# Gated cross-attention followed by a routed mixture-of-experts feed-forward block

A Trainium2 kernel in raw Bass, and a series of changes to it. Each change is traced through the code, then its result is given.

The kernel keeps the activations of all batches in `x1` and runs two phases on them, attention over `B` batches of two halves each and then an expert layer over `NBLK` blocks of `HALF` rows. Each compute engine has its own instruction stream, written as turns of `unit` in attention and of `item` in the expert phase, where work for a coming half or block is interleaved with the current one. In the expert phase nine experts per block pass through `gate_up`, `silu`, `product`, `hidden_hi`, `hidden_lo` and `down`, while transposes, routing and gate weights of the next block share the single PSUM bank `PM`. Matrix products use high and low parts of their operands, and PSUM banks and SBUF slots are reused in rotation. All order between engines and loads comes from counting semaphores such as `t_ps`, `misc_free`, `h_done`, `hl_done` and `w_in`.

## The inputs

The reference program's inputs, by name, type and shape:

~~~text
x: float32 [4, 1024, 256]
ctx_1024: float32 [4, 154, 256]
g_xattn: float32 [1]
g_ffn: float32 [1]
L0_xattn_Wk: float32 [256, 256]
L0_xattn_Wv: float32 [256, 256]
L0_xattn_Wq: float32 [256, 256]
L0_xattn_Wo: float32 [256, 256]
L0_xattn_p_params: float32 [16, 9]
L0_ffn_gate_w: float32 [8, 256]
L0_ffn_correction_bias: float32 [8]
L0_ffn_Wg: float32 [8, 256, 128]
L0_ffn_Wu: float32 [8, 256, 128]
L0_ffn_Wd: float32 [8, 128, 256]
L0_ffn_Wg_s: float32 [256, 128]
L0_ffn_Wu_s: float32 [256, 128]
L0_ffn_Wd_s: float32 [128, 256]
~~~

## The kernel

This version passes the check below. Parts that the changes do not touch are left out, as marked.

~~~python
from contextlib import ExitStack
import concourse.bass as bass
import numpy as np
from concourse import mybir
F32 = mybir.dt.float32
F32R = mybir.dt.float32r
ALU = mybir.AluOpType
ACT = mybir.ActivationFunctionType
AX_X = mybir.AxisListType.X
P = 128
B, S, D = 4, 1024, 256
KL = 154
K1 = KL - P
KPAD = 160
H, HD = 16, 16
DIST = 4
E, I = 8, 128
NT = S // P
C = D // P
HALF = 512
NSTK = H // 2
PAIR = 2 * KL
SW = PAIR + 2 * DIST
NG = H // 4
SCALE = HD ** -0.5
EPS = 1e-5
NEG = -1e30
NE1 = E + 1
ROUTE_SCALE = 2.5
CONST = {}
# ... lines 31 to 36 left out
NKEPT = CONST["ident"][0]
NCONST = _at
# ... lines 39 to 64 left out
def attention(nc, outer, ctx, x1, tg, t):
    def sb(name, shape, dt=F32, where=ctx):
        return where.enter_context(nc.sbuf_tensor(name, shape, dt))
    def sem(name):
        return outer.enter_context(nc.semaphore(name))
    TU = NT // 2
# ... lines 71 to 84 left out
    def con(name, p0=0, p1=P):
        lo, hi = CONST[name]
        return cst[p0:p1, lo:hi]
# ... lines 88 to 108 left out
    den_d = nc.dram_tensor("den_d", (4, NG * HALF), F32).ap()
    rden_d = nc.dram_tensor("rden_d", (4, NG * HALF), F32).ap()
    W = [ctx.enter_context(nc.psum_tensor(f"work{i}", [P, HALF], F32)) for i in range(2)]
    SM = ctx.enter_context(nc.psum_tensor("smax", [P, 2, HALF], F32))
    STP = ctx.enter_context(nc.psum_tensor("sT", [P, 2, HALF], F32))
    ST = [STP[:, i, :] for i in range(2)]
    M_START = (SM, STP)
    OT = [ctx.enter_context(nc.psum_tensor(f"oT{i}", [P, HALF], F32)) for i in range(2)]
    x_in, w_in, c_in = [sem(f"x_in{i}") for i in range(B)], sem("w_in"), sem("ctx_in")
    const_set, pool_set, wq_set, rel_set = sem("const_set"), sem("pool_set"), sem("wq_set"), sem("rel_set")
    rel_step = sem("rel_step")
    waited = sem("waited")
    g_set = sem("g_set")
    stat_s, mv_s, veps_s, rstd_s, xn_s = sem("stat"), sem("mv"), sem("veps"), sem("rstd"), sem("xn")
    xT_ps, xT_hi, work_free = sem("xT_ps"), sem("xT_hi"), sem("work_free")
    k_ps, kp_s, kh_s, kl_s, v_ps = sem("k_ps"), sem("kp"), sem("k_hi"), sem("k_lo"), sem("v_ps")
# ... lines 125 to 133 left out
    NI = 20
    NW0, NWORK = 13, 18
    X_USE, V_USE, Q_USE, K_USE, M_USE, Y_USE = (0, 11), 2, (3, 13), 5, (8, 15), (9, 16)
    K_PARTS = (range(0, 3), range(3, 6), range(6, 8))
    K_STEP, K_READ = (12, 13, 13, 14, 15, 16, 17, 17), (14, 17, 18)
    M0, NM = 3, TU * NSTK // 2
    def m_tile(h, p):
        return (0, 2, 1, 3)[p // NG] if h == 0 else TU + p // NG
    def m_stacks(p):
        s = 2 * (0, 2, 1, 3)[p % NG]
        return slice(s, s + 2)
    def body(unit, b, first=False, last=False):
        unit(b, 0, not first, not last)
        unit(b, 1, True, not last)
    def batches(eng, unit):
        body(unit, 0, first=True)
        with eng.Fori(0, B - 2) as k:
            body(unit, k + 1)
        body(unit, B - 1, last=True)
# ... lines 153 to 155 left out
        eng.wait_ge(exp_s, NI * 2 * B)
    def raw_done(eng):
        eng.wait_ge(raw_s, NG * 2 * B)
    def residual_done(eng):
        eng.wait_ge(work_free, NW0 + NWORK * B + Y_USE[0] + 2)
    def sync(sp, load_weights):
        sp.dma_start(x1[:, 0:NT, :], t["x"][0]).then_inc(x_in[0], 16)
        for dst, src in ((cst[:], t["cst"][:, 0:NKEPT]), (raw[:, 1, 0:2 * P], t["cst"][:, NKEPT:NKEPT + 2 * P]),
                         (rel[:], t["rel"]), (gates[:], t["gates"]),
                         (raw[:, 0, :], t["wq"].rearrange("p c d -> p (c d)")), (wk[:], t["wk"]), (wv[:], t["wv"]),
                         (wo[:], t["wo"])):
            sp.dma_start(dst, src).then_inc(w_in, 16)
        sp.dma_start(ctxb[:], t["ctx"][0]).then_inc(c_in, 16)
        sp.wait_ge(w_in, 8 * 16)
        for i in range(1, B):
            sp.dma_start(x1[:, i * NT:(i + 1) * NT, :], t["x"][i]).then_inc(x_in[i], 16)
        def q_stack(h, part):
            n = slice(h * HALF, (h + 1) * HALF)
            for r, src in enumerate((qh, ql, qh)):
                for i in (2 * part, 2 * part + 1):
                    sp.dma_start(qs[32 * r:32 * r + 32, i::4, n].bitcast(F32),
                                 src[32 * i:32 * i + 32, :, :].bitcast(F32)).then_inc(qs_in[h][part], 16)
        def k_stack(g):
            sp.dma_start(ks[0:96, 2 * g:2 * g + 2, :].bitcast(F32), km[:, 2 * g:2 * g + 2, 0:PAIR].bitcast(F32))\
# ... lines 180 to 185 left out
        def divisors(u):
            sp.wait_ge(raw_s, NG * (u + 1))
            sp.dma_start(den_d.rearrange("j (g n) -> j g n", g=NG), raw[HD::32, :, :]).then_inc(den_out, 16)
            sp.wait_ge(den_out, 16 * (u + 1))
            sp.dma_start(dent[:], den_d.rearrange("j (p n) -> (j p) n", p=32)).then_inc(den_in, 16)
            for j in range(4):
                sp.dma_start(raw[32 * j + HD:32 * j + 32, 0:2, :], raw[32 * j:32 * j + HD, 2:4, :]).then_inc(shift_in, 16)
            sp.wait_ge(rden_s, u + 1)
            sp.dma_start(rden_d.rearrange("j (p n) -> (j p) n", p=32), dent[:]).then_inc(rden_out, 16)
# ... lines 195 to 200 left out
        def unit(b, h, carry, ahead):
# ... lines 202 to 222 left out
            if h == 0 and not ahead:
                for part in range(2):
                    sp.wait_ge(qs_in[1][part], 16 * 6 * B)
                load_weights()
            if h == 0:
# ... lines 228 to 243 left out
        divisors(2 * B - 1)
    def gpsimd(pool):
        nc.gpsimd.memset(va[:], 0.0).then_inc(pool_set, 1)
        nc.gpsimd.memset(vb[:], 0.0).then_inc(pool_set, 1)
        nc.gpsimd.memset(tp[:], 0.0).then_inc(pool_set, 1)
        nc.gpsimd.memset(k2[:].bitcast(F32), 0.0).then_inc(pool_set, 1)
        pool.wait_ge(w_in, 8 * 16)
        def rstd_of(u):
            pool.wait_ge(mv_s, TU * (u + 1))
            nc.gpsimd.tensor_tensor(veps[:], mv[:, :, 1], con("eps"), ALU.add).then_inc(veps_s, 1)
            pool.wait_ge(veps_s, u + 1)
            nc.gpsimd.tensor_tensor(rstd[:], veps[:], con("mhalf"), ALU.pow).then_inc(rstd_s, 1)
        def short_chunk(b):
            pool.wait_ge(kl_s, 2 * (b + 1))
            pool.nop().then_inc(waited, 1)
            for par in range(2):
                src = km[:, par::2, 0:PAIR].rearrange("p s (j k) -> p s j k", j=2)[:, :, :, P:KL]
                dst = k2[0:96, par::2, :].rearrange("p s (q k) -> p s q k", q=4)[:, :, 2 * par:2 * par + 2, 0:K1]
                nc.gpsimd.tensor_copy(dst, src).then_inc(k2_s, 1)
        def values(use):
            pool.wait_ge(work_free, use + 1)
            pool.nop().then_inc(waited, 1)
            nc.gpsimd.tensor_copy(va[:, :, 0:HD], vs[:, 0:D].rearrange("p (h d) -> p h d", h=H)).then_inc(v_s, 1)
            strip = con("strip").unsqueeze(1).unsqueeze(3).broadcast_to([P, NG, 4, HD])
# ... lines 268 to 270 left out
        def near(b, start):
            for i, (dt, band, width) in enumerate(((d0, "band0", P), (d1, "band1", 32))):
                n = 6 * b + 3 * i
                pool.wait_ge(sx_s, 8 * b + 4 * (i + 1))
                if i == 0 and not start:
                    pool.wait_ge(sadd_s, 4 * b)
                if not (i == 0 and start):
                    pool.wait_ge(d_s, 3 * b + i)
                pool.nop().then_inc(waited, 1)
                src = sx[:, i, :, PAIR:SW].rearrange("p s (j d) -> p s j d", j=2)
                nc.gpsimd.tensor_copy(relc[:].rearrange("p (s j) d -> p s j d", j=2), src).then_inc(relc_s, 1)
                pool.wait_ge(relc_s, 2 * b + i + 1)
                rot = con("rot").rearrange("p (r d) -> p r d", r=4).unsqueeze(1).broadcast_to([P, H, 4, DIST])
                nc.gpsimd.tensor_tensor(rotc[:], relc[:].unsqueeze(2).broadcast_to([P, H, 4, DIST]), rot,
                                        ALU.mult).then_inc(rel_step, 1)
                pool.wait_ge(rel_step, n + 1)
                nc.gpsimd.tensor_tensor(rotc[:, :, :, 0:2], rotc[:, :, :, 0:2], rotc[:, :, :, 2:4],
                                        ALU.add).then_inc(rel_step, 1)
                pool.wait_ge(rel_step, n + 2)
                nc.gpsimd.tensor_tensor(relr[:], rotc[:, :, :, 0], rotc[:, :, :, 1], ALU.add).then_inc(rel_step, 1)
                pool.wait_ge(rel_step, n + 3)
                nc.gpsimd.tensor_tensor(
                    dt[:].rearrange("p h (a r) -> p h a r", r=4),
                    relr[:].unsqueeze(2).broadcast_to([P, H, width // 4, 4]),
                    con(band).rearrange("p (a r) -> p a r", r=4).unsqueeze(1).broadcast_to([P, H, width // 4, 4]),
                    ALU.mult).then_inc(d_s, 1)
            pool.wait_ge(d_s, 3 * b + 2)
            nc.gpsimd.tensor_tensor(d1[:], d1[:], con("causal1").unsqueeze(1).broadcast_to([P, H, 32]),
                                    ALU.add).then_inc(d_s, 1)
        def unit(b, h, carry, ahead):
            u = 2 * b + h
            if ahead:
                rstd_of(u + 2)
            if carry and h == 0:
                pool.wait_ge(pv_ps, NG * u)
                values(NW0 + NWORK * (b - 1) + V_USE)
            if h == 1 and ahead:
                near(b + 1, False)
                pool.wait_ge(st_ps, NI * (u + 1))
                short_chunk(b + 1)
        rstd_of(0)
        rstd_of(1)
        short_chunk(0)
        values(7)
        near(0, True)
        batches(pool, unit)
    def scalar(act):
        act.wait_ge(w_in, 8 * 16)
        nc.scalar.activation(tg[:], gates[:], ACT.Tanh).then_inc(g_set, 1)
        nc.scalar.copy(idr[:], raw[:, 1, 0:P]).then_inc(const_set, 1)
        nc.scalar.mul(wqh[:], wq, SCALE).then_inc(wq_set, 1)
        def constants_late():
            nc.scalar.copy(cmask[:], raw[:, 1, P:2 * P]).then_inc(const_set, 1)
            act.wait_ge(rel_set, 3)
            for r, src in enumerate((relh, relh, rell)):
# ... lines 326 to 328 left out
        def selectors():
# ... lines 330 to 334 left out
            nc.scalar.copy(ks[96:128, :, :].rearrange("p s (j k) -> p s j k", j=2),
                           con("head", 96, 128).rearrange("p (s j) -> p s j", j=2).unsqueeze(3)
                           .broadcast_to([32, NSTK, 2, KL])).then_inc(const_set, 1)
        def x_hi(u, use):
            for c in range(C):
                act.wait_ge(xT_ps, 2 * u + c + 1)
                nc.scalar.copy(xth[:, c, :], W[(use + c) % 2][:]).then_inc(xT_hi, 1)
        def k_hi(b, start):
            act.wait_ge(kp_s, 3 * (b + 1))
            if not start:
                act.wait_ge(sm_ps, 2 * NM * b)
                act.wait_ge(k2_s, 2 * b)
                for g in range(NG):
# ... lines 348 to 350 left out
        def q_out(u, use, chunks=range(C)):
            for c in chunks:
                act.wait_ge(q_ps, 2 * u + c + 1)
                nc.scalar.copy(qh[:, c, :], W[(use + c) % 2][:]).then_inc(q_hi, 1)
        def near(b, p, bank=SM):
            act.wait_ge(sm_ps, 2 * NM * b + p + 1)
            nc.scalar.copy(sx[:, m_tile(0, p), m_stacks(p), :], bank[:, :, 0:SW]).then_inc(sx_s, 1)
# ... lines 358 to 362 left out
        def unit(b, h, carry, ahead):
            u = 2 * b + h
            for i in range(NI):
# ... lines 366 to 375 left out
                if i == 11 and ahead:
                    for part in range(2):
                        act.wait_ge(qs_in[1 - h][part], 16 * 6 * (b + h + 1))
                if i in (11, 13) and ahead:
                    q_out(u + 2, NW0 + Q_USE[h], ((i - 11) // 2,))
# ... lines 381 to 389 left out
        x_hi(0, 0)
        q_out(0, 2)
        constants_late()
        k_hi(0, True)
        x_hi(1, 8)
        selectors()
        for part in range(2):
            act.wait_ge(qs_in[0][part], 16 * 6)
        q_out(1, 10)
        for p in range(NM):
            if m_tile(0, p) < 2:
                near(0, p, M_START[p % 2])
        batches(act, unit)
        raw_out(2 * B - 1, 3)
    def vector(dve):
        dve.wait_ge(pool_set, 4)
        nc.vector.memset(va[:, :, HD:HD + 1], 1.0)
        for j in range(4):
            last_one = nc.vector.memset(vb[32 * j:32 * j + K1, :, j, HD:HD + 1], 1.0)
        last_one.then_inc(pool_set, 1)
        def norm_stats(b, h):
            u = 2 * b + h
            for i in range(TU):
                nc.vector.bn_stats(stats[:, i, :], x1[:, b * NT + TU * h + i, :]).then_inc(stat_s, 1)
            dve.wait_ge(stat_s, TU * (u + 1))
            dve.nop().then_inc(waited, 1)
            for i in range(TU):
                nc.vector.bn_aggr(mv[:, i, :], stats[:, i, :]).then_inc(mv_s, 1)
        def normalised(b, h, start=False):
            u = 2 * b + h
            dve.wait_ge(rstd_s, u + 1)
            if not start:
                dve.wait_ge(xT_ps, 2 * u)
            for i in range(TU):
                nc.vector.tensor_scalar(xn[:, i, :], x1[:, b * NT + TU * h + i, :], mv[:, i, 0:1], rstd[:, i:i + 1],
                                        ALU.subtract, ALU.mult).then_inc(xn_s, 1)
        def x_lo(u, use):
            for c in range(C):
                dve.wait_ge(xT_hi, 2 * u + c + 1)
                nc.vector.tensor_tensor(xtl[:, c, :], W[(use + c) % 2][:], xth[:, c, :], ALU.subtract)\
                    .then_inc(work_free, 1)
        def q_lo(u, use, chunks=range(C)):
            for c in chunks:
                dve.wait_ge(q_hi, 2 * u + c + 1)
                nc.vector.tensor_tensor(ql[:, c, :], W[(use + c) % 2][:], qh[:, c, :], ALU.subtract)\
                    .then_inc(work_free, 1)
        def k_in(b, use, part):
            stk = K_PARTS[part]
            dve.wait_ge(k_ps, 3 * b + part + 1)
            nc.vector.tensor_scalar(kp[:, stk.start:stk.stop, :],
                                    W[use % 2][0:96, 0:len(stk) * KL].rearrange("p (s k) -> p s k", s=len(stk)),
                                    rel[0:96, 2 * DIST:], None, ALU.add).then_inc(kp_s, 1)
            dve.wait_ge(kp_s, 3 * b + part + 1)
            nc.vector.nop().then_inc(work_free, 1)
        def v_in(b, use, start):
            dve.wait_ge(v_ps, b + 1)
            if not start:
                dve.wait_ge(v_s, 2 * b)
            nc.vector.tensor_copy(vs[:], W[use % 2][:, 0:D + 64]).then_inc(work_free, 1)
        def k_lo(b):
            for j in range(2):
                lo = km[64:96, :, j * KL:(j + 1) * KL]
                dve.wait_ge(kh_s, 2 * b + j + 1)
                nc.vector.scalar_tensor_tensor(lo, kp[64:96, :, :], con("odd", 64, 96)[:, j:j + 1], lo,
                                               ALU.mult, ALU.subtract).then_inc(kl_s, 1)
        def maximum(b, h, p, bank=SM):
            dve.wait_ge(sm_ps, NM * (2 * b + h) + p + 1)
            stk = m_stacks(p)
            nc.vector.reduce_max(mx[:, m_tile(h, p), 2 * stk.start:2 * stk.stop].rearrange("p (s j) -> p s j", s=2),
                                 bank[:, :, 0:PAIR].rearrange("p s (j k) -> p s j k", j=2), AX_X).then_inc(mx_s, 1)
# ... lines 460 to 463 left out
        def tile0(b, part):
            keys = sx[:, 0, :, 0:PAIR].rearrange("p s (j k) -> p s j k", j=2)[:, :, :, 0:P]
            if part == 0:
                dve.wait_ge(d_s, 3 * b + 1)
                nc.vector.tensor_tensor(keys, keys, by_stack(d0[:]), ALU.add).then_inc(sadd_s, 1)
            elif part == 1:
                dve.wait_ge(sadd_s, 4 * b + 1)
                nc.vector.reduce_max(mx[:, 0, :], keys, AX_X).then_inc(sadd_s, 1)
            else:
                dve.wait_ge(sadd_s, 4 * b + 2)
                nc.vector.tensor_tensor(keys, keys, over(mx[:, 0, :], P), ALU.subtract).then_inc(sub_s, 1)
# ... lines 475 to 507 left out
        def reciprocals(u):
            dve.wait_ge(den_in, 16 * (u + 1))
            nc.vector.reciprocal(dent[:], dent[:]).then_inc(rden_s, 1)
        def divide(u, groups=range(2)):
            dve.wait_ge(rden_in, 128 * (u + 1))
            dve.wait_ge(shift_in, 64 * (u + 1))
            for g in groups:
                nc.vector.tensor_tensor(at[:, g, :], raw[:, g, :], at[:, g, :], ALU.mult).then_inc(at_s, 1)
        def residual(b, h, pr, use):
            dve.wait_ge(y_ps, 2 * (2 * b + h) + pr + 1)
            tile = b * NT + TU * h + 2 * pr
            xs = x1[:, bass.ds(tile, 2), :]
            nc.vector.scalar_tensor_tensor(xs, W[use % 2][:].rearrange("p (t d) -> p t d", t=2), tg[:, 0:1], xs,
                                           ALU.mult, ALU.add).then_inc(work_free, 1)
# ... lines 522 to 524 left out
        def unit(b, h, carry, ahead):
# ... lines 526 to 528 left out
            for i in range(NI):
                p = i - M0
                if 0 <= p < NM and (h == 0 or (ahead and m_tile(mh, p) >= 2)):
                    maximum(mb, mh, p)
                if i == 0 and ahead:
                    norm_stats(b + 1, h)
                if i == 3 and ahead:
                    normalised(b + 1, h)
                if i == 6 and ahead:
                    x_lo(u + 2, NW0 + X_USE[h])
                if i in K_READ and ahead and h == 0:
                    part = K_READ.index(i)
                    k_in(b + 1, NW0 + K_USE + part, part)
                if i == 10 and ahead and h == 0:
                    v_in(b + 1, NW0 + V_USE, False)
                if i == 9 and carry:
                    reciprocals(u - 1)
                if i in (12, 14) and carry:
                    divide(u - 1, ((i - 12) // 2,))
                if diagonal and i in (10, 11, 12):
                    tile0(b + 1, i - 10)
                if i in (11, 13) and ahead:
                    q_lo(u + 2, NW0 + Q_USE[h], ((i - 11) // 2,))
                if i == 12 and not ahead:
                    unused(M_USE[h] - X_USE[h], b, X_USE[h])
                if i == 18:
                    if h == 0 or ahead:
# ... lines 556 to 566 left out
                        k_lo(b + 1)
                    if carry:
                        for pr in range(2):
                            residual(b - 1 + h, 1 - h, pr, NW0 + Y_USE[h] + pr)
                    else:
                        unused(2, b, Y_USE[h])
        dve.wait_ge(x_in[0], 16)
        norm_stats(0, 0)
        dve.wait_ge(w_in, 8 * 16)
        dve.wait_ge(wq_set, 1)
        nc.vector.scalar_tensor_tensor(wql[:], wq, SCALE, wqh[:], ALU.mult, ALU.subtract).then_inc(wq_set, 1)
        nc.vector.tensor_scalar(reld[:], rel[:, DIST:2 * DIST], rel[:, 2 * DIST:], None, ALU.subtract)\
            .then_inc(rel_set, 1)
        dve.wait_ge(rel_set, 1)
        for j in range(2):
            nc.vector.tensor_scalar(relm[:, j, :], reld[:], con("odd")[:, j:j + 1], None, ALU.mult)
            last_one = nc.vector.tensor_scalar(relh[:, j, :], reld[:], con("odd")[:, j:j + 1], None, ALU.mult)
        last_one.then_inc(rel_set, 1)
        dve.wait_ge(rel_set, 2)
        nc.vector.tensor_tensor(rell[:], relm[:], relh[:], ALU.subtract).then_inc(rel_set, 1)
        normalised(0, 0, start=True)
        x_lo(0, 0)
        norm_stats(0, 1)
        q_lo(0, 2)
        normalised(0, 1)
        for part in range(3):
            k_in(0, 4 + part, part)
        v_in(0, 7, True)
        k_lo(0)
        x_lo(1, 8)
        q_lo(1, 10)
        for p in range(NM):
            if m_tile(0, p) >= 2:
                maximum(0, 0, p, M_START[p % 2])
            if p == 8:
                for part in range(3):
                    tile0(0, part)
        minus_max(0, 0, start=True)
        max_out(0, 0, 12, start=True)
        for part in range(3):
            tile1(0, part)
        for i in range(1, B):
            dve.wait_ge(x_in[i], 16)
        dve.wait_ge(g_set, 1)
        batches(dve, unit)
        def last_residual():
            unused(Y_USE[0], B, 0)
            for pr in range(2):
                residual(B - 1, 1, pr, NW0 + Y_USE[0] + pr)
        return lambda: reciprocals(2 * B - 1), lambda: divide(2 * B - 1), last_residual
    def tensor(pe):
        pe.wait_ge(w_in, 8 * 16)
        pe.wait_ge(wq_set, 2)
        ident = idr[:].bitcast(F32)
        pe.wait_ge(const_set, 1)
        def work(b, use):
            pe.wait_ge(work_free, NW0 + NWORK * b + use - 1)
            return W[(NW0 + use) % 2]
        START = NWORK - NW0
        def transposes(u, b, use, chunks=range(C)):
            for c in chunks:
                if not (isinstance(u, int) and u == 0):
                    pe.wait_ge(work_free, NW0 + NWORK * b + use + c - 1)
                w = W[(NW0 + use + c) % 2]
                pe.wait_ge(xn_s, TU * (u + 1))
                for j in range(TU):
                    last_one = nc.tensor.transpose(w[:, j * P:(j + 1) * P], xn[:, j, c * P:(c + 1) * P], ident)
                last_one.then_inc(xT_ps, 1)
# ... lines 635 to 756 left out
        def project(b, h, pr, use_b, use):
# ... lines 758 to 764 left out
            last_one.then_inc(y_ps, 1)
        def unit(b, h, carry, ahead):
            u = 2 * b + h
            start = h == 0 and not carry
# ... lines 769 to 786 left out
                        max_T(b + h, 1 - h, b, M_USE[h])
                    if carry:
                        for pr in range(2):
                            project(b - 1 + h, 1 - h, pr, b, Y_USE[h] + pr)
        transposes(0, -1, START)
        queries(-1, START, START + 2)
        keys(0, -1, START + 4)
        values_in(0, -1, START + 7)
        transposes(1, -1, START + 8)
        queries(-1, START + 8, START + 10)
        pe.wait_ge(pool_set, 5)
        pe.wait_ge(const_set, 5)
        for p in range(NM):
            if p in (0, 2):
                pe.wait_ge(qs_in[0][p // 2], 16 * 6)
            if p == 0:
                pe.wait_ge(kl_s, 2)
            if 2 <= p < 6:
                pe.wait_ge(sx_s, p - 1)
            elif 6 <= p < 10:
# ... lines 807 to 822 left out
def experts(nc, ctx, x1, tg, t, out, attend):
    (attend_sync, attend_gpsimd, attend_scalar, attend_vector, attend_tensor, scores_done, exp_done, raw_done,
     residual_done) = attend
    def sb(name, shape, dt=F32):
        return ctx.enter_context(nc.sbuf_tensor(name, shape, dt))
    def sem(name):
        return ctx.enter_context(nc.semaphore(name))
    TB = HALF // P
    NBLK = B * S // HALF
    NR = 2 * E + 1
    XW = 2 * C * I + D
    wx = sb("wx", [P, NE1, XW])
    cst = sb("cst2", [P, NCONST])
    def con(name, p0=0, p1=P):
        lo, hi = CONST[name]
        return cst[p0:p1, lo:hi]
# ... lines 839 to 861 left out
    R = 3
    sg = sb("sg", [P, R, HALF])
    hh, hl = sb("hh", [P, R, HALF], F32R), sb("hl", [P, R, HALF], F32R)
    def bank(name):
        return ctx.enter_context(nc.psum_tensor(name, [P, HALF], F32))
    PY = [bank("py0"), bank("py1")]
    PG = [bank("pg0"), bank("pg1")]
    PM, PC = bank("pm"), bank("pc")
    PU = [bank("pu0"), bank("pu1")]
# ... lines 871 to 881 left out
    RG = 2
    PER = 2 * NE1
    NROUTE = 20
    LAST = NBLK // 2 - 1
    def turns(eng, item):
        item(0, 0, False)
        item(0, 1, False)
        with eng.Fori(0, LAST) as k:
            for i in range(2, PER + 2):
                item(k, i, False)
        for i in range(2, PER):
            item(LAST, i, True)
    def place(k, i, last):
        return 2 * k + i // NE1, i % NE1, not (last and i >= NE1)
    @block.sync
    def _(sp):
        def load_weights():
            for dst, src in ((cst[:], t["cst"]), (bias[:], t["bias"]), (gw[:], t["gw"])):
                sp.dma_start(dst, src).then_inc(c_in, 16)
            for e in range(NE1):
                sp.dma_start(wx[:, e, :], t["wx"][:, e, :]).then_inc(w_in[e], 16)
        attend_sync(sp, load_weights)
        with sp.Fori(0, NBLK) as n:
            sp.wait_ge(fin_s, 2 * (n + 1))
            sp.nop().then_inc(waited, 1)
            sp.dma_start(out[n], x1[:, bass.ds(n * TB, TB), :]).then_inc(out_s, 16)
        sp.wait_ge(out_s, 16 * NBLK)
    @block.gpsimd
    def _(pool):
        attend_gpsimd(pool)
        scores_done(pool)
        nc.gpsimd.memset(gst[:].bitcast(F32), 0.0).then_inc(gst_s, 1)
        nc.gpsimd.memset(cwc[:], 1.0).then_inc(gst_s, 1)
        pool.sem_inc(hl_done, R)
        pool.wait_ge(c_in, 3 * 16)
        def rstd_of(n):
            pool.wait_ge(mv_s, TB * (n + 1))
            nc.gpsimd.tensor_tensor(veps[:], mv[:, :, 1], con("eps"), ALU.add).then_inc(veps_s, 1)
            pool.wait_ge(veps_s, n + 1)
            nc.gpsimd.tensor_tensor(rstd[:], veps[:], con("mhalf"), ALU.pow).then_inc(rstd_s, 1)
        def hidden_lo(k, i):
            m = PER * k + i
            pool.wait_ge(hh_s, m + 1)
            pool.wait_ge(hid_free, m + 1)
            nc.gpsimd.tensor_tensor(hl[:, i % R, :], sg[:, i % R, :], hh[:, i % R, :], ALU.subtract).then_inc(hl_done, 1)
        def item(k, i, last):
            n, e, ahead = place(k, i, last)
            hidden_lo(k, i)
            if ahead and e == 0:
                rstd_of(n + 1)
        rstd_of(0)
        turns(pool, item)
    @block.scalar
    def _(act):
        attend_scalar(act)
        scores_done(act)
        act.sem_inc(misc_free, 1)
        act.wait_ge(c_in, 3 * 16)
        nc.scalar.copy(gwh[:], gw[:]).then_inc(tab_s, 1)
        nc.scalar.copy(selr[:], cst[0:NR, CONST["expert"][0]:CONST["expert"][1]].unsqueeze(2)
                       .broadcast_to([NR, NE1, P])).then_inc(tab_s, 1)
        def x_hi(n, slot, chunks=range(C)):
            if not (isinstance(n, int) and n == 0):
                act.wait_ge(gu_ps, 1 + NE1 * (n - 1))
            for c in chunks:
                act.wait_ge(t_ps, 2 * n + c + 1)
                nc.scalar.copy(xh[:, slot, c, :], PM[:]).then_inc(t_hi, 1)
        def scores(n):
            act.wait_ge(lg_ps, n + 1)
            act.wait_ge(route, NROUTE * n)
            nc.scalar.activation(sc[:], PM[:, 0:TB * E].rearrange("p (t e) -> p t e", t=TB), ACT.Sigmoid)\
                .then_inc(sc_s, 1)
        def silu(k, i):
            m = PER * k + i
            act.wait_ge(gu_ps, 1 + m + 1)
            act.wait_ge(hl_done, m + 1)
            nc.scalar.activation(sg[:, i % R, :], PG[i % RG][:], ACT.Silu).then_inc(sg_s, 1)
        def hidden_hi(k, i):
            m = PER * k + i
            act.wait_ge(h_done, m + R + 1)
            act.wait_ge(hid_free, m + 1)
            nc.scalar.copy(hh[:, i % R, :], sg[:, i % R, :]).then_inc(hh_s, 1)
        def item(k, i, last):
            n, e, ahead = place(k, i, last)
            if not (last and i == PER - 1):
                silu(k, i + 1)
            hidden_hi(k, i)
            if ahead and e in (2, 3):
                x_hi(n + 1, (i // NE1 + 1) % 2, (e - 2,))
            if ahead and e == 5:
                scores(n + 1)
        for e in range(NE1):
            if e == 1:
                x_hi(0, 0)
            act.wait_ge(w_in[e], 16)
            nc.scalar.copy(wxh[:, e, :], wx[:, e, :]).then_inc(w_hi, 1)
            if e == 4:
                scores(0)
        silu(0, 0)
        turns(act, item)
    @block.vector
    def _(dve):
# ... lines 984 to 993 left out
        nc.vector.tensor_copy(gst[:, :, E:2 * E], gwl[:].bitcast(F32)).then_inc(gst_s, 1)
        def norm_stats(n):
            for i in range(TB):
                nc.vector.bn_stats(stats[:, i, :], x1[:, n * TB + i, :]).then_inc(stat_s, 1)
            dve.wait_ge(stat_s, TB * (n + 1))
            dve.nop().then_inc(waited, 1)
            for i in range(TB):
                nc.vector.bn_aggr(mv[:, i, :], stats[:, i, :]).then_inc(mv_s, 1)
        def normalised(n):
            dve.wait_ge(rstd_s, n + 1)
            dve.wait_ge(t_ps, 2 * n)
            for i in range(TB):
                nc.vector.tensor_scalar(xn[:, i, :], x1[:, n * TB + i, :], mv[:, i, 0:1], rstd[:, i:i + 1],
                                        ALU.subtract, ALU.mult).then_inc(xn_s, 1)
        def x_lo(n, slot, chunks=range(C)):
            for c in chunks:
                dve.wait_ge(t_hi, 2 * n + c + 1)
                nc.vector.tensor_tensor(xl[:, slot, c, :], PM[:], xh[:, slot, c, :], ALU.subtract).then_inc(misc_free, 1)
        def router_out(n):
            dve.wait_ge(gl_ps, n + 1)
            dve.wait_ge(lg_ps, n)
            nc.vector.tensor_copy(lgT[:], PM[0:2 * E, :]).then_inc(misc_free, 1)
        def routing(n, part):
            at = [0 if part == 0 else 8]
            def step(ins):
                ins.then_inc(route, 1)
                at[0] += 1
                dve.wait_ge(route, NROUTE * n + at[0])
            def along(ap, axis, shape):
                return ap.unsqueeze(axis).broadcast_to(shape)
            def lower(k):
                return con(f"lower{k}").rearrange("p (a b) -> p a b", a=k).unsqueeze(1).broadcast_to([P, TB, k, k])
            tt = nc.vector.tensor_tensor
            if part == 0:
                dve.wait_ge(sc_s, n + 1)
                step(tt(scc[:], sc[:], bias[:].unsqueeze(1).broadcast_to([P, TB, E]), ALU.add))
                step(tt(gs[:], scc[:, :, 0::2], scc[:, :, 1::2], ALU.add))
                sh = [P, TB, 4, 4]
                step(tt(g_gt[:], along(gs[:], 2, sh), along(gs[:], 3, sh), ALU.is_gt))
                step(tt(g_eq[:], along(gs[:], 2, sh), along(gs[:], 3, sh), ALU.is_equal))
                step(tt(g_eq[:], g_eq[:], lower(4), ALU.mult))
                step(tt(g_gt[:], g_gt[:], g_eq[:], ALU.add))
                step(nc.vector.reduce_sum(rank_g[:], g_gt[:], AX_X))
                step(nc.vector.scalar_tensor_tensor(
                    vch[:].rearrange("p t (g j) -> p t g j", j=2), along(rank_g[:], 3, [P, TB, 4, 2]), 2.0,
                    scc[:].rearrange("p t (g j) -> p t g j", j=2), ALU.is_lt, ALU.mult))
            else:
                sh = [P, TB, E, E]
                step(tt(e_gt[:], along(vch[:], 2, sh), along(vch[:], 3, sh), ALU.is_gt))
                step(tt(e_eq[:], along(vch[:], 2, sh), along(vch[:], 3, sh), ALU.is_equal))
                step(tt(e_eq[:], e_eq[:], lower(E), ALU.mult))
                step(tt(e_gt[:], e_gt[:], e_eq[:], ALU.add))
                step(nc.vector.reduce_sum(rank_e[:], e_gt[:], AX_X))
                step(nc.vector.scalar_tensor_tensor(wsel[:], rank_e[:], 4.0, sc[:], ALU.is_lt, ALU.mult))
                step(nc.vector.reduce_sum(winv[:], wsel[:], AX_X))
                step(nc.vector.tensor_scalar(winv[:], winv[:], 1e-20, 1.0 / ROUTE_SCALE, ALU.add, ALU.mult))
                step(nc.vector.reciprocal(winv[:], winv[:]))
                step(tt(cw[:], wsel[:], along(winv[:], 2, [P, TB, E]), ALU.mult))
                dve.wait_ge(ct_ps, n)
                step(nc.vector.tensor_scalar(cwc[:, :, 0:E].bitcast(F32R), cw[:], 1.0, None, ALU.mult))
                step(tt(cwc[:, :, E:2 * E], cw[:], cwc[:, :, 0:E], ALU.subtract))
        def weights_in(n, slot):
            dve.wait_ge(ct_ps, n + 1)
            if not (isinstance(n, int) and n == 0):
                dve.wait_ge(cb_ps, 1 + NE1 * (n - 1))
            nc.vector.tensor_copy(cwt[:, slot, :], PM[0:NR, :]).then_inc(misc_free, 1)
        def product(k, i):
            m = PER * k + i
            dve.wait_ge(sg_s, m + 1)
            nc.vector.tensor_tensor(sg[:, i % R, :], PU[i % RG][:], sg[:, i % R, :], ALU.mult).then_inc(gu_free, 1)
            dve.wait_ge(gu_free, m + RG + 1)
            dve.wait_ge(cb_ps, 1 + m + 1)
            dve.wait_ge(hl_done, m + 1)
            nc.vector.tensor_tensor(sg[:, i % R, :], PC[:], sg[:, i % R, :], ALU.mult).then_inc(h_done, 1)
        def residual(n):
            for pr in range(2):
                if pr == 0:
                    dve.wait_ge(y_ps, n + 1)
                else:
                    dve.wait_ge(hid_free, NE1 * (n + 1) + R)
                xs = x1[:, bass.ds(n * TB + 2 * pr, 2), :]
                nc.vector.scalar_tensor_tensor(xs, PY[pr][:].rearrange("p (t d) -> p t d", t=2), tg[:, 1:2], xs,
                                               ALU.mult, ALU.add).then_inc(fin_s, 1)
        def item(k, i, last):
            n, e, ahead = place(k, i, last)
            slot = (i // NE1 + 1) % 2
            product(k, i)
            if ahead and e == 7:
                weights_in(n + 1, slot)
            if e == 1 and i >= NE1:
                residual(n - 1)
            if ahead and e == 0:
                norm_stats(n + 1)
            if ahead and e == 1:
                normalised(n + 1)
            if ahead and e in (2, 3):
                x_lo(n + 1, slot, (e - 2,))
            if ahead and e == 4:
                router_out(n + 1)
            if ahead and e in (5, 6):
                routing(n + 1, e - 5)
        norm_stats(0)
        normalised(0)
        attend_reciprocals()
        for e in range(NE1):
            dve.wait_ge(w_hi, e + 1)
            nc.vector.tensor_tensor(wxl[:, e, :], wx[:, e, :], wxh[:, e, :], ALU.subtract).then_inc(w_lo, 1)
            if e == 0:
                x_lo(0, 0)
            if e == 2:
# ... lines 1104 to 1115 left out
    def _(pe):
# ... lines 1117 to 1120 left out
        pe.sem_inc(cb_ps, 1)
        pe.wait_ge(tab_s, 3)
        ident = con("ident")
        pe.wait_ge(gst_s, 3)
        def split3(a, b):
            return ((a[0], b[1]), (a[1], b[0]), (a[0], b[0]))
        def transposes(n, chunks=range(C)):
            for c in chunks:
                pe.wait_ge(misc_free, 4 * n + c + 1)
                if c == 0:
                    pe.wait_ge(xn_s, TB * (n + 1))
                for j in range(TB):
                    last = nc.tensor.transpose(PM[:, j * P:(j + 1) * P], xn[:, j, c * P:(c + 1) * P], ident)
                last.then_inc(t_ps, 1)
        def router(n, slot):
            pe.wait_ge(misc_free, 4 * n + 3)
            for c in range(C):
                for k, xa in enumerate((xl, xh)):
                    last = nc.tensor.matmul(PM[:], gst[:, c, :], xa[:, slot, c, :], start=(c == 0 and k == 0),
                                            stop=(c == C - 1 and k == 1))
            last.then_inc(gl_ps, 1)
        def logits(n):
            pe.wait_ge(misc_free, 4 * n + 4)
            for j in range(TB):
                last = nc.tensor.matmul(PM[:, j * E:(j + 1) * E], lgT[:, j * P:(j + 1) * P],
                                        con("expert", 0, 2 * E)[:, 0:E], start=True, stop=True)
            last.then_inc(lg_ps, 1)
        def weights_T(n):
            pe.wait_ge(sc_s, n + 1)
            pe.wait_ge(route, NROUTE * (n + 1))
            for j in range(TB):
                last = nc.tensor.transpose(PM[0:NR, j * P:(j + 1) * P], cwc[:, j, :], ident)
            last.then_inc(ct_ps, 1)
        def gate_up(k, i):
            m = PER * k + i
            u, e = divmod(i % PER, NE1)
            pe.wait_ge(gu_free, m + 1)
            pe.wait_ge(w_lo, e + 1)
            for o, out_ in ((0, PG[i % RG]), (C * I, PU[i % RG])):
                first = True
                for c in range(C):
                    w = slice(o + c * I, o + (c + 1) * I)
                    for wa, xa in split3((wxh, wxl), (xh, xl)):
                        last = nc.tensor.matmul(out_[:], wa[:, e, w], xa[:, u, c, :], start=first,
                                                stop=(c == C - 1 and wa is wxh and xa is xh))
                        first = False
            last.then_inc(gu_ps, 1)
        def weight(k, i):
            m = PER * k + i
            u, e = divmod(i % PER, NE1)
            pe.wait_ge(h_done, m + R)
            if e == 0:
                pe.wait_ge(misc_free, 4 * (2 * k + i // NE1 + 1) + 1)
            nc.tensor.matmul(PC[:], selr[:, e, :], cwt[:, u, :], start=True, stop=True).then_inc(cb_ps, 1)
        def down(k, i):
            m = PER * k + i
            n, e = 2 * k + i // NE1, i % NE1
            pe.wait_ge(hl_done, m + R + 1)
            if e == 0:
                pe.wait_ge(fin_s, 2 * n)
            for j in range(TB):
                q = slice(j * P, (j + 1) * P)
                y = PY[j // 2][:, (j % 2) * D:(j % 2 + 1) * D]
                for s, (ha, wa) in enumerate(split3((hh, hl), (wxh, wxl))):
                    last = nc.tensor.matmul(y, ha[:, i % R, q], wa[:, e, 2 * C * I:XW],
                                            start=(e == 0 and s == 0 and j % 2 == 0), stop=(e == NE1 - 1 and s == 2),
                                            skip_group_check=True)
                if j == TB - 1:
                    last.then_inc(hid_free, 1)
                elif e == NE1 - 1 and j == 1:
                    last.then_inc(y_ps, 1)
        def item(k, i, last):
            n, e, ahead = place(k, i, last)
            if not (last and i + 2 >= PER):
                gate_up(k, i + 2)
            down(k, i)
            if not (last and i + 2 >= PER):
                weight(k, i + 2)
            if ahead and e in (1, 2):
                transposes(n + 1, (e - 1,))
            if ahead and e == 3:
                router(n + 1, (i // NE1 + 1) % 2)
            if ahead and e == 4:
                logits(n + 1)
            if ahead and e == 6:
                weights_T(n + 1)
        transposes(0)
        router(0, 0)
        logits(0)
        raw_done(pe)
        gate_up(0, 0)
# ... lines 1212 to 1218 left out
def program(nc, t, out):
    with ExitStack() as outer:
        x1 = outer.enter_context(nc.sbuf_tensor("x1", [P, B * NT, D], F32))
        tg = outer.enter_context(nc.sbuf_tensor("tg", [P, 2], F32))
# ... lines 1223 to 1225 left out
def kernel(x, ctx_1024, g_xattn, g_ffn, L0_xattn_Wk, L0_xattn_Wv, L0_xattn_Wq, L0_xattn_Wo, L0_xattn_p_params,
# ... lines 1227 to 1243 left out
    arrays = {
# ... lines 1245 to 1247 left out
        "rel": np.tile(np.asarray(L0_xattn_p_params), (P // HD, 1)),
        "gates": np.tile(np.concatenate([np.asarray(g_xattn), np.asarray(g_ffn)])[None], (P, 1)),
        "wq": rows(np.asarray(L0_xattn_Wq).T),
        "wk": np.tile(rows(np.asarray(L0_xattn_Wk).T).reshape(P, C, NSTK, 1, 32), (1, 1, 1, 3, 1)).reshape(P, C, NSTK, 96),
        "wv": rows(np.asarray(L0_xattn_Wv).T),
        "wo": wo.transpose(2, 0, 3, 1, 4).reshape(P, 2, D),
        "bias": np.tile(np.asarray(L0_ffn_correction_bias)[None], (P, 1)),
# ... lines 1255 to 1259 left out
    t = {name[3:]: nc.dram_tensor(name, a.shape, F32, kind="ExternalInput").ap() for name, a in arrays.items()}
    t["x"] = t["x"].rearrange("(b t p) d -> b p t d", b=B, p=P)
    out = nc.dram_tensor("out", (B * S, D), F32, kind="ExternalOutput").ap()
# ... lines 1263 to 1266 left out
~~~

## The check

Each version is built for the chip and then run in the instruction-level simulator with its race detector on. The run must end, and the outputs must be finite and agree with the reference within bounds. A version can fail by a data race (a PSUM bank conflict among them), a semaphore race, a deadlock, NaN or inf, wrong values, a read of memory that it has not written, or a refusal by the build. The simulator fills memory that was never written with NaN and refuses most reads of bytes that still belong to an earlier tile.

## Change 1, to the kernel above

~~~diff
--- before.py
+++ after.py
@@ -966,9 +966,9 @@
             if not (last and i == PER - 1):
                 silu(k, i + 1)
             hidden_hi(k, i)
-            if ahead and e in (2, 3):
-                x_hi(n + 1, (i // NE1 + 1) % 2, (e - 2,))
-            if ahead and e == 5:
+            if ahead and e == 2:
+                x_hi(n + 1, (i // NE1 + 1) % 2)
+            if ahead and e == 4:
                 scores(n + 1)
         for e in range(NE1):
             if e == 1:
~~~

In the scalar engine's expert `item`, both chunks of `x_hi` now run at `e == 2` and `scores` runs at `e == 4`, one step earlier. Two things are to be checked: whether the tensor engine can reach the second `t_ps` increment while the scalar engine waits for it inside one item, and whether `lg_ps` can reach `n + 1` without scalar work queued behind `scores`.

Let m = `PER * k + i` and N = n + 1. At e == 2 the scalar engine issues `silu(k, i + 1)` and `hidden_hi(k, i)` before `x_hi`. Chunk 0 needs `t_ps` at 2N + 1, raised at tensor turn e == 1. Chunk 1 needs 2N + 2, raised at tensor turn e == 2 behind `gate_up(k, i + 2)`, `down(k, i)` and `weight(k, i + 2)`. These need product m, `hidden_lo` of m and product m + 1, which rest on the `silu` and `hidden_hi` already issued. Chunk 0's `t_hi` lets `x_lo` lift `misc_free` to 4N + 2 for the second `transposes`, so the increment arrives.

`scores(N)` waits for `logits(N)` at tensor turn e == 4, which needs `misc_free` at 4N + 4 from `router_out(N)`; its `gl_ps` comes from tensor turn e == 3. The `weight(k, i + 2)` ahead of `logits` needs product m + 1, the first step of vector turn e == 5, before `routing(n + 1, 0)` waits on `sc_s`. Its `silu(k, i + 1)` precedes `scores`, so no scalar work queued behind it is needed.

Verdict: it passes the check.

Result: the version passed the check.

## Change 2, to the kernel above

~~~diff
--- before.py
+++ after.py
@@ -1193,9 +1193,8 @@
             n, e, ahead = place(k, i, last)
             if not (last and i + 2 >= PER):
                 gate_up(k, i + 2)
+                weight(k, i + 2)
             down(k, i)
-            if not (last and i + 2 >= PER):
-                weight(k, i + 2)
             if ahead and e in (1, 2):
                 transposes(n + 1, (e - 1,))
             if ahead and e == 3:
~~~

In the tensor engine's expert `item`, `weight(k, i + 2)` now runs directly after `gate_up(k, i + 2)` and before `down(k, i)`. Two things are to be checked: whether the `h_done` count that `weight` awaits can be reached before `down(k, i)` has run, and whether at block boundaries the waits on `misc_free` and `fin_s` form no cycle with `weights_in` and `residual`.

Let m = `PER * k + i`. `weight(k, i + 2)` awaits `h_done` at m + 2 + R. `hidden_hi` takes m + R + 1 as product m, so this count is product m + 1. That product needs `silu` of m + 1, `weight` of m + 1 and `hl_done` at m + 2. The first two rest on `gate_up` and `weight` from the tensor turn before. `pool.sem_inc(hl_done, R)` starts that count at 3, so `hidden_lo` is needed only up to m - 2. `down` of m stands in none of these chains.

At e == 7 the moved `weight` opens block n + 1 and needs `misc_free` at 4(n + 2) + 1 from `weights_in(n + 1)`. The vector engine runs this behind product m, whose `weight` ran two tensor turns before, and its `ct_ps` comes from e == 6. At e == 0 `down` waits `fin_s` at 2n. `residual(n - 1)` follows product 9n + 1 and needs `down` of 9n - 1, one tensor turn past. Every chain leads to earlier tensor work, so no cycle closes.

Verdict: it passes the check.

Result: the version passed the check.

## Change 3, on top of change 1

~~~diff
--- before.py
+++ after.py
@@ -247,7 +247,7 @@
         nc.gpsimd.memset(vb[:], 0.0).then_inc(pool_set, 1)
         nc.gpsimd.memset(tp[:], 0.0).then_inc(pool_set, 1)
         nc.gpsimd.memset(k2[:].bitcast(F32), 0.0).then_inc(pool_set, 1)
-        pool.wait_ge(w_in, 8 * 16)
+        pool.wait_ge(w_in, 5 * 16)
         def rstd_of(u):
             pool.wait_ge(mv_s, TU * (u + 1))
             nc.gpsimd.tensor_tensor(veps[:], mv[:, :, 1], con("eps"), ALU.add).then_inc(veps_s, 1)
@@ -315,7 +315,7 @@
         near(0, True)
         batches(pool, unit)
     def scalar(act):
-        act.wait_ge(w_in, 8 * 16)
+        act.wait_ge(w_in, 5 * 16)
         nc.scalar.activation(tg[:], gates[:], ACT.Tanh).then_inc(g_set, 1)
         nc.scalar.copy(idr[:], raw[:, 1, 0:P]).then_inc(const_set, 1)
         nc.scalar.mul(wqh[:], wq, SCALE).then_inc(wq_set, 1)
@@ -393,10 +393,11 @@
         k_hi(0, True)
         x_hi(1, 8)
         selectors()
-        for part in range(2):
-            act.wait_ge(qs_in[0][part], 16 * 6)
-        q_out(1, 10)
         for p in range(NM):
+            if p == NM // 2:
+                for part in range(2):
+                    act.wait_ge(qs_in[0][part], 16 * 6)
+                q_out(1, 10)
             if m_tile(0, p) < 2:
                 near(0, p, M_START[p % 2])
         batches(act, unit)
@@ -940,10 +941,10 @@
         nc.scalar.copy(gwh[:], gw[:]).then_inc(tab_s, 1)
         nc.scalar.copy(selr[:], cst[0:NR, CONST["expert"][0]:CONST["expert"][1]].unsqueeze(2)
                        .broadcast_to([NR, NE1, P])).then_inc(tab_s, 1)
-        def x_hi(n, slot, chunks=range(C)):
+        def x_hi(n, slot):
             if not (isinstance(n, int) and n == 0):
                 act.wait_ge(gu_ps, 1 + NE1 * (n - 1))
-            for c in chunks:
+            for c in range(C):
                 act.wait_ge(t_ps, 2 * n + c + 1)
                 nc.scalar.copy(xh[:, slot, c, :], PM[:]).then_inc(t_hi, 1)
         def scores(n):
@@ -1005,8 +1006,8 @@
             for i in range(TB):
                 nc.vector.tensor_scalar(xn[:, i, :], x1[:, n * TB + i, :], mv[:, i, 0:1], rstd[:, i:i + 1],
                                         ALU.subtract, ALU.mult).then_inc(xn_s, 1)
-        def x_lo(n, slot, chunks=range(C)):
-            for c in chunks:
+        def x_lo(n, slot):
+            for c in range(C):
                 dve.wait_ge(t_hi, 2 * n + c + 1)
                 nc.vector.tensor_tensor(xl[:, slot, c, :], PM[:], xh[:, slot, c, :], ALU.subtract).then_inc(misc_free, 1)
         def router_out(n):
@@ -1078,20 +1079,22 @@
             n, e, ahead = place(k, i, last)
             slot = (i // NE1 + 1) % 2
             product(k, i)
-            if ahead and e == 7:
-                weights_in(n + 1, slot)
             if e == 1 and i >= NE1:
                 residual(n - 1)
             if ahead and e == 0:
                 norm_stats(n + 1)
             if ahead and e == 1:
                 normalised(n + 1)
-            if ahead and e in (2, 3):
-                x_lo(n + 1, slot, (e - 2,))
+            if ahead and e == 2:
+                x_lo(n + 1, slot)
+            if ahead and e == 3:
+                router_out(n + 1)
             if ahead and e == 4:
-                router_out(n + 1)
-            if ahead and e in (5, 6):
-                routing(n + 1, e - 5)
+                routing(n + 1, 0)
+            if ahead and e == 5:
+                routing(n + 1, 1)
+            if ahead and e == 6:
+                weights_in(n + 1, slot)
         norm_stats(0)
         normalised(0)
         attend_reciprocals()
@@ -1124,8 +1127,8 @@
         pe.wait_ge(gst_s, 3)
         def split3(a, b):
             return ((a[0], b[1]), (a[1], b[0]), (a[0], b[0]))
-        def transposes(n, chunks=range(C)):
-            for c in chunks:
+        def transposes(n):
+            for c in range(C):
                 pe.wait_ge(misc_free, 4 * n + c + 1)
                 if c == 0:
                     pe.wait_ge(xn_s, TB * (n + 1))
@@ -1193,16 +1196,15 @@
             n, e, ahead = place(k, i, last)
             if not (last and i + 2 >= PER):
                 gate_up(k, i + 2)
+                weight(k, i + 2)
             down(k, i)
-            if not (last and i + 2 >= PER):
-                weight(k, i + 2)
-            if ahead and e in (1, 2):
-                transposes(n + 1, (e - 1,))
+            if ahead and e == 1:
+                transposes(n + 1)
+            if ahead and e == 2:
+                router(n + 1, (i // NE1 + 1) % 2)
             if ahead and e == 3:
-                router(n + 1, (i // NE1 + 1) % 2)
-            if ahead and e == 4:
                 logits(n + 1)
-            if ahead and e == 6:
+            if ahead and e == 5:
                 weights_T(n + 1)
         transposes(0)
         router(0, 0)
~~~

The change lowers the gpsimd and scalar `w_in` waits to `5 * 16`, moves `q_out(1, 10)` into the `near` loop, and regroups the expert block's steps earlier. Two things are to be checked: whether both chunks of `transposes` at `e == 1` can finish without a circular wait through `misc_free`, and whether `w_in` at 80 proves that `cst`, `raw`, `rel`, `gates` have landed.

Let N = n + 1. Tensor turn e == 1 calls `transposes(n + 1)` behind `gate_up`, `weight` and `down`. Chunk 1 waits `misc_free` at 4N + 2, raised by `x_lo` chunk 0 at vector turn e == 2. That needs `t_hi` from scalar turn e == 2, whose `silu` uses the `gate_up` just issued and whose `hidden_hi` uses product e == 2, served by `weight` of tensor turn e == 0. None of this awaits chunk 1, so no circle closes.

`sync` posts eight loads on `w_in`, 16 each and 128 in all: `cst`, two parts of `raw`, `rel`, `gates`, `wk`, `wv`, `wo`, with no wait between them. `act.wait_ge(w_in, 5 * 16)` asks for any 80. The Trainium skill, page "DMA: Bandwidth & Descriptors", states that completion is not FIFO and that later loads on a shared semaphore can fill the count. So `wk`, `wv` and `wo` can supply 48 of the 80 while early loads are in flight, and `gates` or `raw` is read unlanded. The gpsimd wait has the same fault behind four memsets; the scalar wait opens its stream and is met first, as a semaphore race.

Verdict: it fails with a semaphore race.

Result: the version failed with a semaphore race.

~~~text
SemaphoreRace: Activation (I-805) waits for semaphore $104 w_in >= 80, which can be met by SP (I-53) (incremented it to 16), SP (I-54) (incremented it to 32), SP (I-55) (incremented it to 48), SP (I-56) (incremented it to 64), SP (I-57) (incremented it to 80) and also by SP (I-56) (incremented it to 64), SP (I-57) (incremented it to 80), SP (I-58) (incremented it to 96), SP (I-59) (incremented it to 112), SP (I-60) (incremented it to 128): on hardware the wait may pass after either.
~~~

## Change 4, on top of change 1

This one passes the check and is taken as given; some later changes start from it.

~~~diff
--- before.py
+++ after.py
@@ -415,12 +415,12 @@
             dve.nop().then_inc(waited, 1)
             for i in range(TU):
                 nc.vector.bn_aggr(mv[:, i, :], stats[:, i, :]).then_inc(mv_s, 1)
-        def normalised(b, h, start=False):
+        def normalised(b, h, tiles=range(TU), start=False):
             u = 2 * b + h
             dve.wait_ge(rstd_s, u + 1)
             if not start:
                 dve.wait_ge(xT_ps, 2 * u)
-            for i in range(TU):
+            for i in tiles:
                 nc.vector.tensor_scalar(xn[:, i, :], x1[:, b * NT + TU * h + i, :], mv[:, i, 0:1], rstd[:, i:i + 1],
                                         ALU.subtract, ALU.mult).then_inc(xn_s, 1)
         def x_lo(u, use):
@@ -532,8 +532,8 @@
                     maximum(mb, mh, p)
                 if i == 0 and ahead:
                     norm_stats(b + 1, h)
-                if i == 3 and ahead:
-                    normalised(b + 1, h)
+                if i in (3, 4) and ahead:
+                    normalised(b + 1, h, (2 * (i - 3), 2 * (i - 3) + 1))
                 if i == 6 and ahead:
                     x_lo(u + 2, NW0 + X_USE[h])
                 if i in K_READ and ahead and h == 0:
@@ -543,8 +543,8 @@
                     v_in(b + 1, NW0 + V_USE, False)
                 if i == 9 and carry:
                     reciprocals(u - 1)
-                if i in (12, 14) and carry:
-                    divide(u - 1, ((i - 12) // 2,))
+                if i in (13, 14) and carry:
+                    divide(u - 1, (i - 13,))
                 if diagonal and i in (10, 11, 12):
                     tile0(b + 1, i - 10)
                 if i in (11, 13) and ahead:
@@ -966,8 +966,8 @@
             if not (last and i == PER - 1):
                 silu(k, i + 1)
             hidden_hi(k, i)
-            if ahead and e == 2:
-                x_hi(n + 1, (i // NE1 + 1) % 2)
+            if ahead and e in (1, 2):
+                x_hi(n + 1, (i // NE1 + 1) % 2, (e - 1,))
             if ahead and e == 4:
                 scores(n + 1)
         for e in range(NE1):
@@ -1082,18 +1082,19 @@
                 weights_in(n + 1, slot)
             if e == 1 and i >= NE1:
                 residual(n - 1)
+            if not last and e == NE1 - 1:
+                norm_stats(n + 2)
             if ahead and e == 0:
-                norm_stats(n + 1)
-            if ahead and e == 1:
                 normalised(n + 1)
-            if ahead and e in (2, 3):
-                x_lo(n + 1, slot, (e - 2,))
-            if ahead and e == 4:
+            if ahead and e in (1, 2):
+                x_lo(n + 1, slot, (e - 1,))
+            if ahead and e == 3:
                 router_out(n + 1)
             if ahead and e in (5, 6):
                 routing(n + 1, e - 5)
         norm_stats(0)
         normalised(0)
+        norm_stats(1)
         attend_reciprocals()
         for e in range(NE1):
             dve.wait_ge(w_hi, e + 1)
@@ -1196,11 +1197,11 @@
             down(k, i)
             if not (last and i + 2 >= PER):
                 weight(k, i + 2)
-            if ahead and e in (1, 2):
-                transposes(n + 1, (e - 1,))
+            if ahead and e in (0, 1):
+                transposes(n + 1, (e,))
+            if ahead and e == 2:
+                router(n + 1, (i // NE1 + 1) % 2)
             if ahead and e == 3:
-                router(n + 1, (i // NE1 + 1) % 2)
-            if ahead and e == 4:
                 logits(n + 1)
             if ahead and e == 6:
                 weights_T(n + 1)
~~~

## Change 5, on top of change 4

~~~diff
--- before.py
+++ after.py
@@ -927,9 +927,10 @@
         def item(k, i, last):
             n, e, ahead = place(k, i, last)
             hidden_lo(k, i)
-            if ahead and e == 0:
-                rstd_of(n + 1)
+            if not last and e == NE1 - 1:
+                rstd_of(n + 2)
         rstd_of(0)
+        rstd_of(1)
         turns(pool, item)
     @block.scalar
     def _(act):
~~~

On the gpsimd engine, the expert phase now calls `rstd_of(1)` before the loop and `rstd_of(n + 2)` at each block's last expert, instead of `rstd_of(n + 1)` at the first. Two things are to be checked: whether `rstd` is overwritten only after `normalised` has read the previous block's values, and whether each awaited `mv_s` count is reachable, with every block served exactly once.

`rstd_of(n + 2)` writes `rstd` after waiting `mv_s` at TB(n + 3), raised by `norm_stats(n + 2)` at vector turn e == 8. The reader `normalised(n + 1)` is at vector turn e == 0 and raises `xn_s`. `x_lo` at turns e == 1 and 2 awaits `t_hi`, which follows `t_ps` and so `xn_s`; the reads are finished before turn 8. Before the loop `rstd_of(1)` waits `mv_s` at 8, from `bn_aggr` steps held until four `bn_stats` issued after `normalised(0)` have completed. The Trainium skill, page "PSUM — Partial Sum Buffer", states that the VectorE queue is strict FIFO, so block 0's `rstd` has been read.

On the vector engine only `product` stands before `norm_stats(n + 2)` in turn e == 8, and its `hl_done` at 9n + 9 needs `hidden_lo` only up to 9n + 5. `norm_stats(1)` needs no gpsimd step that stands behind `rstd_of(0)`. So each count is reachable. `not last and e == NE1 - 1` holds at i = 8 and 17 for k = 0 to 2, so n runs 0 to 5: with blocks 0 and 1, all eight are served once.

Verdict: it passes the check.

Result: the version passed the check.

## Change 6, on top of change 4

~~~diff
--- before.py
+++ after.py
@@ -420,7 +420,7 @@
             dve.wait_ge(rstd_s, u + 1)
             if not start:
                 dve.wait_ge(xT_ps, 2 * u)
-            for i in tiles:
+            for i in range(TU):
                 nc.vector.tensor_scalar(xn[:, i, :], x1[:, b * NT + TU * h + i, :], mv[:, i, 0:1], rstd[:, i:i + 1],
                                         ALU.subtract, ALU.mult).then_inc(xn_s, 1)
         def x_lo(u, use):
@@ -927,9 +927,10 @@
         def item(k, i, last):
             n, e, ahead = place(k, i, last)
             hidden_lo(k, i)
-            if ahead and e == 0:
-                rstd_of(n + 1)
+            if not last and e == NE1 - 1:
+                rstd_of(n + 2)
         rstd_of(0)
+        rstd_of(1)
         turns(pool, item)
     @block.scalar
     def _(act):
~~~

Attention's `normalised` now loops over `range(TU)` instead of `tiles`, and the expert phase's `rstd_of` runs a block further ahead. Two things are to be checked: whether `rstd_of(n + 2)` overwrites `rstd` only after `normalised(n + 1)` has read it, and whether each attention half adds exactly `TU` to `xn_s`, with no `xn` write left once `transposes` may read.

`rstd_of(n + 2)` waits `mv_s` at TB(n + 3), raised by `norm_stats(n + 2)` at vector turn e == 8. `normalised(n + 1)` reads `rstd` at turn e == 0, and `x_lo` at turn e == 1 awaits `t_hi`, which follows its `xn_s`. The overwrite comes after the read.

In attention, `unit` calls `normalised` at i == 3 and again at i == 4. Each call now runs `for i in range(TU)`, so a half writes `xn` tiles 0 to 3 twice and adds 8 to `xn_s` where `transposes` allows `TU` = 4. The second call waits on `rstd_s` and `xT_ps`, which prove this half's `bn_aggr` and older transposes. Neither wait covers the first call's writes, so the repeated write of tile 0 is unordered against the first: a data race.

That pair alone carries equal values and would not harm a chip. The count could: halves 0 and 1 give 8, half 2 lifts it to 16, and `transposes` of half 3, which waits for 16, no longer waits for its own `xn`. That comes a half later, so the write at i == 4 is met first.

Verdict: it fails with a data race.

Result: the version failed with a data race.

~~~text
RaceCondition: Single-core race (core 0)
WRITE(xn) without proper synchronization with prior op WRITE(xn) which is DVE instruction #78, but this WRITE is only synchronized with DVE instructions through #77.
Prior Instruction I-1971 : DVE TensorScalarPtr wait:S[xT_ps]>=4 out=[dt.float32@xn_set:[[1024, 128], [1, 256]]] in=[dt.float32@x1_set+2048:[[8192, 128], [1, 256]], dt.float32@mv_set:[[8, 128], [1, 1]], dt.float32@rstd_set:[[4, 128], [1, 1]]] op0=AluOpType.subtract reverse0=False op1=AluOpType.mult reverse1=False apply_transpose=False is_tensor_scalar_addr=False is_scalar_tensor_tensor=False is_tensor_tensor_scan=False negate_second_output=False  update:S[xn]++1
[cut]
~~~

## Change 7, on top of change 1

~~~diff
--- before.py
+++ after.py
@@ -586,16 +586,18 @@
         nc.vector.tensor_tensor(rell[:], relm[:], relh[:], ALU.subtract).then_inc(rel_set, 1)
         normalised(0, 0, start=True)
         x_lo(0, 0)
+        q_lo(0, 2)
+        dve.wait_ge(x_in[0], 16)
         norm_stats(0, 1)
-        q_lo(0, 2)
         normalised(0, 1)
         for part in range(3):
             k_in(0, 4 + part, part)
         v_in(0, 7, True)
         k_lo(0)
         x_lo(1, 8)
-        q_lo(1, 10)
         for p in range(NM):
+            if p == NM // 2:
+                q_lo(1, 10)
             if m_tile(0, p) >= 2:
                 maximum(0, 0, p, M_START[p % 2])
             if p == 8:
@@ -615,7 +617,7 @@
                 residual(B - 1, 1, pr, NW0 + Y_USE[0] + pr)
         return lambda: reciprocals(2 * B - 1), lambda: divide(2 * B - 1), last_residual
     def tensor(pe):
-        pe.wait_ge(w_in, 8 * 16)
+        pe.wait_ge(w_in, 5 * 16)
         pe.wait_ge(wq_set, 2)
         ident = idr[:].bitcast(F32)
         pe.wait_ge(const_set, 1)
@@ -940,10 +942,10 @@
         nc.scalar.copy(gwh[:], gw[:]).then_inc(tab_s, 1)
         nc.scalar.copy(selr[:], cst[0:NR, CONST["expert"][0]:CONST["expert"][1]].unsqueeze(2)
                        .broadcast_to([NR, NE1, P])).then_inc(tab_s, 1)
-        def x_hi(n, slot, chunks=range(C)):
+        def x_hi(n, slot):
             if not (isinstance(n, int) and n == 0):
                 act.wait_ge(gu_ps, 1 + NE1 * (n - 1))
-            for c in chunks:
+            for c in range(C):
                 act.wait_ge(t_ps, 2 * n + c + 1)
                 nc.scalar.copy(xh[:, slot, c, :], PM[:]).then_inc(t_hi, 1)
         def scores(n):
@@ -1005,8 +1007,8 @@
             for i in range(TB):
                 nc.vector.tensor_scalar(xn[:, i, :], x1[:, n * TB + i, :], mv[:, i, 0:1], rstd[:, i:i + 1],
                                         ALU.subtract, ALU.mult).then_inc(xn_s, 1)
-        def x_lo(n, slot, chunks=range(C)):
-            for c in chunks:
+        def x_lo(n, slot):
+            for c in range(C):
                 dve.wait_ge(t_hi, 2 * n + c + 1)
                 nc.vector.tensor_tensor(xl[:, slot, c, :], PM[:], xh[:, slot, c, :], ALU.subtract).then_inc(misc_free, 1)
         def router_out(n):
@@ -1078,20 +1080,22 @@
             n, e, ahead = place(k, i, last)
             slot = (i // NE1 + 1) % 2
             product(k, i)
-            if ahead and e == 7:
-                weights_in(n + 1, slot)
             if e == 1 and i >= NE1:
                 residual(n - 1)
             if ahead and e == 0:
                 norm_stats(n + 1)
             if ahead and e == 1:
                 normalised(n + 1)
-            if ahead and e in (2, 3):
-                x_lo(n + 1, slot, (e - 2,))
+            if ahead and e == 2:
+                x_lo(n + 1, slot)
+            if ahead and e == 3:
+                router_out(n + 1)
             if ahead and e == 4:
-                router_out(n + 1)
-            if ahead and e in (5, 6):
-                routing(n + 1, e - 5)
+                routing(n + 1, 0)
+            if ahead and e == 5:
+                routing(n + 1, 1)
+            if ahead and e == 6:
+                weights_in(n + 1, slot)
         norm_stats(0)
         normalised(0)
         attend_reciprocals()
@@ -1124,8 +1128,8 @@
         pe.wait_ge(gst_s, 3)
         def split3(a, b):
             return ((a[0], b[1]), (a[1], b[0]), (a[0], b[0]))
-        def transposes(n, chunks=range(C)):
-            for c in chunks:
+        def transposes(n):
+            for c in range(C):
                 pe.wait_ge(misc_free, 4 * n + c + 1)
                 if c == 0:
                     pe.wait_ge(xn_s, TB * (n + 1))
@@ -1193,16 +1197,15 @@
             n, e, ahead = place(k, i, last)
             if not (last and i + 2 >= PER):
                 gate_up(k, i + 2)
+                weight(k, i + 2)
             down(k, i)
-            if not (last and i + 2 >= PER):
-                weight(k, i + 2)
-            if ahead and e in (1, 2):
-                transposes(n + 1, (e - 1,))
+            if ahead and e == 1:
+                transposes(n + 1)
+            if ahead and e == 2:
+                router(n + 1, (i // NE1 + 1) % 2)
             if ahead and e == 3:
-                router(n + 1, (i // NE1 + 1) % 2)
-            if ahead and e == 4:
                 logits(n + 1)
-            if ahead and e == 6:
+            if ahead and e == 5:
                 weights_T(n + 1)
         transposes(0)
         router(0, 0)
~~~

The change lowers the tensor engine's `w_in` wait to `5 * 16`, reorders `q_lo` among the vector engine's opening steps, and regroups the expert steps earlier. Two things are to be checked: whether the tensor engine's reads of `wk`, `wv` and `wo` are ordered after their loads, and whether everything awaited in the first half of the `maximum` loop can happen before `q_lo(1, 10)`.

`wk`, `wv` and `wo` are the last three of eight loads on `w_in`. The tensor engine's next line is `pe.wait_ge(wq_set, 2)`. Its two increments come from `nc.scalar.mul(wqh[:], wq, SCALE)` and the vector engine's `wql` step, both behind `w_in` at 128. The reads are therefore ordered.

`NM` is 16, and `m_tile(0, p)` is 2 for p = 4 to 7, so the loop's first half awaits `sm_ps` at 5 to 8. The printed waits of those tensor steps are `qs_in[0]`, `kl_s` at 2 and `sx_s` up to 4, supplied by `q_lo(0, 2)`, `k_lo(0)` and four scalar `near` copies. None needs `q_lo(1, 10)`.

What decides is the lowered wait itself. Eight loads add 16 each, 128 in all, and none is held back for another. `pe.wait_ge(w_in, 5 * 16)` can be met by the first five, or by five that include `wk`, `wv` and `wo`, since each load's engines finish independently. The detector refuses such a wait as a semaphore race, at the tensor engine's first line. A chip would not be harmed here, because `wq_set` holds the reads back.

Verdict: it fails with a semaphore race.

Result: the version failed with a semaphore race.

~~~text
SemaphoreRace: PE (I-3420) waits for semaphore $104 w_in >= 80, which can be met by SP (I-53) (incremented it to 16), SP (I-54) (incremented it to 32), SP (I-55) (incremented it to 48), SP (I-56) (incremented it to 64), SP (I-57) (incremented it to 80) and also by SP (I-56) (incremented it to 64), SP (I-57) (incremented it to 80), SP (I-58) (incremented it to 96), SP (I-59) (incremented it to 112), SP (I-60) (incremented it to 128): on hardware the wait may pass after either.
~~~
